# A change to a kernel

A Trainium2 kernel in raw Bass for eight cores. Each change is traced through the code before it is run; then its result is given, and at the end why.

## The inputs

From the reference program:

~~~python
kernel_name = 'mk_sandwich_d1_jaxref_1024_06d1b7'
~~~

The reference program's inputs, by name, type and shape, before any split over the cores:

~~~text
L0_attn_x: float32 [8, 2048, 1024]
L0_attn_in_proj_w: float32 [4096, 1024]
L0_attn_conv_w: float32 [2048, 1, 4]
L0_attn_conv_b: float32 [2048]
L0_attn_x_proj_w: float32 [33, 2048]
L0_attn_dt_proj_w: float32 [2048, 1]
L0_attn_dt_proj_b: float32 [2048]
L0_attn_A_log: float32 [2048, 16]
L0_attn_D: float32 [2048]
L0_attn_out_proj_w: float32 [1024, 2048]
L0_ffn_Wq: float32 [16, 1024, 64]
L0_ffn_Wk: float32 [16, 1024, 64]
L0_ffn_Wv: float32 [16, 8, 1024, 64]
L0_ffn_Wo: float32 [16, 8, 64, 1024]
L0_ffn_Wsel_v: float32 [16, 8, 1024]
L0_ffn_Wsel_o: float32 [16, 8, 1024]
L0_ffn_ln1_g: float32 [1024]
L0_ffn_ln1_b: float32 [1024]
L0_ffn_ln2_g: float32 [1024]
L0_ffn_ln2_b: float32 [1024]
L0_ffn_W1: float32 [1024, 4096]
L0_ffn_b1: float32 [4096]
L0_ffn_W2: float32 [4096, 1024]
L0_ffn_b2: float32 [1024]
~~~

## The kernel

This version passes the check below. Parts that the changes do not touch are left out, as marked.

~~~python
import numpy as np
import ml_dtypes
from contextlib import ExitStack
import concourse.bass as bass
import concourse.mybir as mybir
from concourse.bass_utils import run_bass_kernel_spmd
F32 = mybir.dt.float32
BF16 = mybir.dt.bfloat16
FP16 = mybir.dt.float16
AF = mybir.ActivationFunctionType
OP = mybir.AluOpType
AX = mybir.AxisListType
bf16 = ml_dtypes.bfloat16
S, D, DIN, NN = 2048, 1024, 2048, 16
ST, DC, KD = 16, 16, 8
TC, TW = 4, 512
HH, PP, EE, FF = 16, 64, 8, 4096
EPS = 1e-5
def _host_prep(inp):
# ... lines 20 to 24 left out
    aux["winp_x"] = t[:16].copy()
    aux["winp_z"] = t[16:].copy()
# ... lines 27 to 34 left out
    aux["alog"] = np.ascontiguousarray(
        alog.reshape(DC, 128, NN).transpose(1, 0, 2).reshape(128, DC * NN))
# ... lines 37 to 84 left out
def _build():
    nc = bass.Bass("TRN2", target_bir_lowering=False)
    def din(name, shape, dt=F32):
        return nc.dram_tensor(name, list(shape), dt, kind="ExternalInput").ap()
# ... lines 89 to 96 left out
    d_alog = din("alog", [128, DC * NN])
# ... lines 98 to 114 left out
    d_out = nc.dram_tensor("out", [S, D], F32, kind="ExternalOutput").ap()
    d_x1sp = nc.dram_tensor("x1_sp", [S, D], F32, kind="Internal").ap()
    d_xpd = nc.dram_tensor("xp_d", [65, S], BF16, kind="Internal").ap()
    d_asp = nc.dram_tensor("a_sp", [S, D], BF16, kind="Internal").ap()
    d_mhat = nc.dram_tensor("mhat_sp", [16, S], BF16, kind="Internal").ap()
    d_osp = nc.dram_tensor("o_sp", [16, 64, S], BF16, kind="Internal").ap()
    d_w1b = nc.dram_tensor("w1b", [32, 128, 1024], BF16, kind="Internal").ap()
# ... lines 122 to 127 stand in the diff
    ident_16 = nc.inline_tensor(np.eye(128, dtype=np.float16), name="ident16").ap()
    p2np = np.zeros((2, 128), dtype=bf16)
    p2np[0, :64] = 1
    p2np[1, 64:] = 1
# ... lines 132 to 138 left out
    sbt = lambda name, shape, dt: es.enter_context(nc.sbuf_tensor(name, list(shape), dt))
    c_convw = sbt("c_convw", [128, DC * 4], F32)
    c_convb = sbt("c_convb", [128, DC], F32)
    c_dskip = sbt("c_dskip", [128, DC], F32)
    c_dtw = sbt("c_dtw", [128, DC], F32)
    c_dtb = sbt("c_dtb", [128, DC], F32)
    c_A = sbt("c_A", [128, DC * NN], F32)
    c_id = sbt("c_id", [128, 128], BF16)
# ... lines 147 to 158 left out
    semn, cnt = {}, {}
    def mksem(*names):
        for n in names:
            semn[n] = es.enter_context(nc.semaphore(n))
            cnt[n] = 0
# ... lines 164 to 170 stand in the diff
        return cnt[name]
    def wge(eng, name, val):
        if val > 0:
            eng.wait_ge(semn[name], val)
    def dma(eng, qname, out, in_):
        eng.dma_start(out=out, in_=in_).then_inc(semn[qname], 16)
        cnt[qname] += 16
        return cnt[qname]
    def repl_ap(src_row_ap, width, off_elems=0, nparts=128):
        t0 = src_row_ap
        return bass.AP(t0.tensor, t0.offset + off_elems,
                       [[t0.ap[0][0], 1], [0, nparts], [1, width]])
    block = es.enter_context(nc.Block())
    @block.sync
    def _(sync):
        for dst, src in [(c_convw, d_convw), (c_convb, d_convb), (c_dskip, d_dskip),
                         (c_dtw, d_dtw), (c_dtb, d_dtb),
                         (c_id, ident_bf), (c_id16, ident_16), (c_p2, p2pat), (c_p16, p16pat),
                         (c_ones64, ones64), (c_b1, d_b1), (c_b2, d_b2row)]:
            dma(sync, "qc", dst[:], src)
    QS_CONST = cnt["qc"]
    @block.gpsimd
    def _(gp):
        dma(gp, "qga", c_A[:], d_alog)
    QG_ALOG = cnt["qga"]
    @block.scalar
    def _(s):
        wge(s, "qga", QG_ALOG)
        inc(s.activation(c_A[:], c_A[:], AF.Exp), "s")
    S_AEXP = cnt["s"]
    @block.vector
    def _(v):
        v.memset(c_eps[:], EPS)
        wge(v, "s", S_AEXP)
        inc(v.tensor_scalar(c_A[:], c_A[:], -1.0, None, op0=OP.mult), "v")
# ... lines 206 to 218 left out
    def _(sync):
        for g in range(4):
            buf = xga if g % 2 == 0 else xgb
            if g >= 2:
                wge(sync, "v", A_V0 + 3 * (g - 1))
            for i in range(4):
                sti = g * 4 + i
                dma(sync, "ax0" if g % 2 == 0 else "ax1", buf[:, i * D:(i + 1) * D],
                    d_x[sti * 128:(sti + 1) * 128, :])
    @block.vector
    def _(v):
        for g in range(4):
            buf = xga if g % 2 == 0 else xgb
            wge(v, "ax0" if g % 2 == 0 else "ax1", 16 * 4 * (g // 2 + 1))
            for i in range(4):
                last = v.tensor_reduce(stA["sum"][:, i:i + 1],
                                       buf[:, i * D:(i + 1) * D], axis=AX.X, op=OP.add)
# ... lines 236 to 238 left out
            for i in range(4):
                last = v.scalar_tensor_tensor(stA["var"][:, i:i + 1],
                                              stA["ssq"][:, i:i + 1], 1.0 / D,
                                              stA["m2"][:, i:i + 1],
                                              op0=OP.mult, op1=OP.subtract)
# ... lines 244 to 247 left out
            for i in range(4):
                last = v.tensor_scalar(xng[:, i * D:(i + 1) * D],
                                       buf[:, i * D:(i + 1) * D],
                                       stA["nm"][:, i:i + 1], stA["r"][:, i:i + 1],
                                       op0=OP.add, op1=OP.mult)
            inc(last, "v")
    @block.scalar
    def _(s):
        def evacA(g):
            wge(s, "t", A_T0 + g + 1)
            for j in range(8):
                last = s.copy(ln0T(j)[:, g * 512:(g + 1) * 512],
# ... lines 260 to 292 left out
    def _(t):
        wge(t, "qc", QS_CONST)
        for g in range(4):
            wge(t, "v", A_V0 + 3 * g + 3)
            if g >= 1:
                wge(t, "eps", A_E0 + g)
            for j in range(8):
                for i in range(4):
                    last = t.transpose(psT[:, (j * 4 + i) * 128:(j * 4 + i + 1) * 128],
                                       xng[:, i * D + j * 128: i * D + (j + 1) * 128],
                                       c_id[:])
            inc(last, "t")
# ... lines 305 to 309 left out
    sbb = lambda name, shape, dt: esSB.enter_context(nc.sbuf_tensor(name, list(shape), dt))
    wbufB = [sbb(f"wbufB{i}", [128, 1024], BF16) for i in range(2)]
    xsB = [sbb(f"xsB{i}", [128, 2051], F32) for i in range(2)]
    caccB = [sbb(f"caccB{i}", [128, 2048], F32) for i in range(2)]
    B_T0, B_S0, B_V0, B_E0 = (cnt["t"], cnt["s"], cnt["v"], cnt["eps"])
    @block.vector
    def _(v):
        v.memset(xsB[0][:, 0:3], 0.0)
        inc(v.memset(xsB[1][:, 0:3], 0.0), "v")
    B_VMEM = cnt["v"]
    @block.gpsimd
    def _(gp):
        wge(gp, "eps", A_EVAC_END)
        for m in range(16):
            if m >= 2:
                wge(gp, "t", B_T0 + m - 1)
            dma(gp, "bw0" if m % 2 == 0 else "bw1", wbufB[m % 2][:], d_winpx[m])
            dma(gp, "wzc", d_wzb[m], d_winpz[m])
    @block.tensor
    def _(t):
        for m in range(16):
            wge(t, "bw0" if m % 2 == 0 else "bw1", 16 * (m // 2 + 1))
            if m == 0:
                wge(t, "eps", A_EVAC_END)
            if m >= 2:
                wge(t, "eps", B_E0 + (m - 2) + 1)
            ps = psA if m % 2 == 0 else psB
            for n in range(4):
                for k in range(8):
                    last = t.matmul(ps[:, n * 512:(n + 1) * 512],
                                    wbufB[m % 2][:, k * 128:(k + 1) * 128],
                                    ln0T(k)[:, n * 512:(n + 1) * 512],
                                    start=(k == 0), stop=(k == 7))
            inc(last, "t")
    @block.scalar
    def _(s):
# ... lines 346 to 348 left out
        for m in range(16):
# ... lines 350 to 355 left out
            for n in range(4):
                last = s.copy(xsB[m % 2][:, 3 + n * 512: 3 + (n + 1) * 512],
# ... lines 358 to 364 left out
    def _(v):
        wge(v, "qc", QS_CONST)
        for m in range(16):
# ... lines 368 to 371 left out
            f = inc(v.tensor_scalar(ca[:], x0[:, 0:2048],
                                    c_convw[:, 4 * m: 4 * m + 1],
                                    c_convb[:, m:m + 1], op0=OP.mult, op1=OP.add), "vf")
            for kk in range(1, 4):
                wge(v, "vf", f)
                last = v.scalar_tensor_tensor(ca[:], x0[:, kk:kk + 2048],
                                              c_convw[:, 4 * m + kk: 4 * m + kk + 1],
                                              ca[:], op0=OP.mult, op1=OP.add)
                if kk < 3:
                    f = inc(last, "vf")
# ... lines 382 to 387 stand in the diff
        dma(gp, "qcx", xprojT_sb[:], d_xprojT)
    @block.tensor
    def _(t):
        wge(t, "qcx", 16)
        wge(t, "s", B_SILU_END)
        for n in range(4):
            ps = psA if n % 2 == 0 else psB
            if n == 0:
                wge(t, "eps", B_E0 + 16)
            if n >= 2:
                wge(t, "eps", C_E0 + (n - 2) + 1)
            for k in range(16):
                last = t.matmul(ps[0:65, 0:512],
                                xprojT_sb[:, k * 65:(k + 1) * 65],
                                xc_tile(k)[:, n * 512:(n + 1) * 512],
                                start=(k == 0), stop=(k == 15))
            inc(last, "t")
    @block.scalar
    def _(s):
        for n in range(4):
            wge(s, "t", C_T0 + n + 1)
            ps = psA if n % 2 == 0 else psB
            inc(s.copy(xp_sb[0:65, n * 512:(n + 1) * 512], ps[0:65, 0:512]), "eps")
    @block.sync
    def _(sync):
        for n in range(4):
            wge(sync, "eps", C_E0 + n + 1)
            dma(sync, "xps", d_xpd[:, n * 512:(n + 1) * 512],
                xp_sb[0:65, n * 512:(n + 1) * 512])
# ... lines 417 to 422 left out
    def _(t):
        wge(t, "eps", C_E0 + 4)
        for st in range(16):
            last = t.transpose(psBT[:, st * 16:(st + 1) * 16],
                               xp_sb[0:16, st * 128:(st + 1) * 128],
                               c_id[0:16, 0:16])
        inc(last, "t")
    @block.scalar
    def _(s):
        wge(s, "t", BT_T0 + 1)
        inc(s.copy(c_bT[:], psBT[:, 0:256]), "eps")
# ... lines 434 to 437 left out
    sbd = lambda name, shape, dt: esSD.enter_context(nc.sbuf_tensor(name, list(shape), dt))
    psD = lambda name, shape, dt: esSD.enter_context(nc.psum_tensor(name, list(shape), dt))
    NX, LAG, NH, NHC, NDA, NWO = 3, 8, 8, 4, 4, 4
    psX = psD("psX", [128, NX * TW], F32)
    psY = [psD(f"psY{i}", [128, TW], F32) for i in range(2)]
    psZ = psD("psZ", [128, TW], F32)
    psO = psD("psO", [128, 1024], F32)
    dtr_b = [sbd(f"dtr_b{i}", [128, TW], BF16) for i in range(2)]
    cb_sb = sbd("cb_sb", [128, NN * TW], BF16)
    diagB = [sbd(f"diagB{i}", [128, NN * 128], BF16) for i in range(8)]
    dtD = [sbd(f"dtD{i}", [128, TW], F32) for i in range(2)]
    daD = [sbd(f"daD{i}", [128, TW], F32) for i in range(NDA)]
    uD = [sbd(f"uD{i}", [128, TW], BF16) for i in range(2)]
# ... lines 451 to 456 stand in the diff
    woD = [sbd(f"woD{i}", [128, 1024], BF16) for i in range(NWO)]
    xrD = sbd("xrD", [128, D], F32)
    srcbD = sbd("srcbD", [128, D], BF16)
    bnD = sbd("bnD", [128, 12], F32)
    mvD = [sbd(f"mvD{i}", [128, 2], F32) for i in range(2)]
    lvD = [sbd(f"lvD{i}", [128, 1], F32) for i in range(2)]
    rD = [sbd(f"rD{i}", [128, 1], F32) for i in range(2)]
# ... lines 464 to 470 stand in the diff
    NTOK = TC * 4
    chunk = lambda di: slice((di // DC) * TW, (di // DC + 1) * TW)
    xch = lambda di: xc_tile(di % DC)[:, chunk(di)]
    OPQ, OPK = 60, 2
    ops = {}
    for i in range(NTOK - 4):
        base = (i // 4 + 1) * DC * NN + OPQ * (i % 4) + 20
        for k in range(16):
            ops.setdefault(base + OPK * k, []).append(("op", i, k))
        for nm, at in [("lnA", 33), ("xrm", 34), ("lnC", 36), ("lnD", 37), ("src", 39)]:
            ops.setdefault(base + at, []).append((nm, i, 0))
# ... lines 482 to 492 left out
    def op_pe(t, i, k):
        if k == 0:
# ... lines 495 to 497 left out
            if tail_buf(i) and j is None:
                wge(t, "scv", NG)
            if i % 4 == 0:
                wge(t, "gy", (i // 4 + 1) * DC)
# ... lines 502 to 508 left out
        inc(last, "ot")
    def stats_dve(v, src, b):
        v.bn_stats(bnD[:, 0:6], src[:, 0:512])
        wge(v, "vf", inc(v.bn_stats(bnD[:, 6:12], src[:, 512:1024]), "vf"))
# ... lines 513 to 519 left out
    def op_dve(v, nm, i):
        if nm == "lnA":
            wge(v, "ot", 16 * (i + 1))
            stats_dve(v, pso(i), 0)
        elif nm == "lnC":
            wge(v, "lns", 2 * i + 1)
            inc(v.scalar_tensor_tensor(xrt(i), pso(i), rD[0][:, 0:1], xrt(i),
                                       op0=OP.mult, op1=OP.add), "ln")
# ... lines 528 to 532 left out
    def op_act(s, nm, i):
# ... lines 534 to 538 left out
        elif nm == "src":
# ... lines 540 to 543 left out
            rstd_act(s, 1)
            inc(s.activation(srct(i), xrt(i), AF.Identity, scale=rD[1][:, 0:1],
                             bias=nmD[1][:, 0:1]), "lns")
    def dt_act(s, di):
# ... lines 548 to 561 stand in the diff
            wge(s, "gy", di - 1)
        inc(s.activation(szD[di % 2][:], psZ[:], AF.Silu), "szs")
    def ut_act(s, di):
        wge(s, "ut", di + 1)
# ... lines 566 to 578 stand in the diff
                            start=True, stop=True)
        inc(last, "ut")
    def z_pe(t, di):
        wge(t, "ute", di + 1)
        wge(t, f"wz{di % 2}", 16 * (di // 2 + 1))
        for k in range(8):
# ... lines 585 to 606 stand in the diff
    @block.vector
    def _(v):
# ... lines 609 to 623 stand in the diff
                        op_dve(v, nm, i)
                wge(v, "da", g + 1)
# ... lines 626 to 636 stand in the diff
                                         hcol[:, c0:c0 + 1],
                                         op0=OP.mult, op1=OP.add), "scv")
        for i in range(NTOK - 4, NTOK):
            for nm in ["lnA", "lnC", "lnD"]:
                op_dve(v, nm, i)
    @block.scalar
    def _(s):
        wge(s, "qc", QS_CONST)
# ... lines 645 to 651 stand in the diff
            if n == 1 and di + 1 < NDI:
                if (di + 1) % DC == 0:
                    tc1 = (di + 1) // DC
                    wge(s, f"dtr{tc1 % 2}", 16 * (tc1 // 2 + 1))
# ... lines 656 to 665 stand in the diff
            if n == 0:
                wge(s, "dts", di + 1)
            if g >= NDA:
                wge(s, "scv", g - NDA + 1)
            dc = di % DC
            inc(s.activation(daD[g % NDA][:], dtD[di % 2][:], AF.Exp,
                             scale=c_A[:, dc * NN + n: dc * NN + n + 1]), "da")
        for i in range(NTOK - 4, NTOK):
            for nm in ["xrm", "src"]:
                op_act(s, nm, i)
    @block.tensor
    def _(t):
        wge(t, "eps", BT_DONE)
        wge(t, "qc", QS_CONST)
        ut_pe(t, 0)
        for g in range(NG + LAG):
            di, n = g // NN, g % NN
            if g < NG:
                tc = di // DC
                if g % (DC * NN) == 0:
                    wge(t, "dg", 32 * (tc + 1))
                if n == 0:
                    wge(t, "ute", di + 1)
                if g >= NX:
                    wge(t, "scv", g - NX + 1)
# ... lines 691 to 696 left out
                inc(last, "bx")
                if n == 1:
                    z_pe(t, di)
                if n == 11 and di + 1 < NDI:
                    ut_pe(t, di + 1)
            gl = g - LAG
# ... lines 703 to 714 stand in the diff
                if nm == "op":
                    op_pe(t, i, k)
        for i in range(NTOK - 4, NTOK):
            for k in range(16):
                op_pe(t, i, k)
    @block.gpsimd
    def _(gp):
        def diag_gp(tc, sb, n2):
# ... lines 723 to 725 left out
            idb = bass.AP(c_id[:].tensor, c_id[:].offset, [c_id[:].ap[0], [0, 2], [1, 128]])
            bcol = bass.AP(c_bT[:].tensor, c_bT[:].offset + blk * 16 + n2 * 2,
                           [c_bT[:].ap[0], [1, 2], [0, 128]])
            inc(gp.tensor_tensor(o, idb, bcol, op=OP.mult), "dg")
        wge(gp, "qc", QS_CONST)
# ... lines 731 to 735 left out
        for p in range(NG // 2):
            tc = p // (DC * 8)
            if p % (DC * 8) == 0:
                if p == 0:
                    todo = ([("c", d_woutb[k], d_woutT[k]) for k in range(16)]
                            + [("pc", d_wob[4 * k:4 * k + 4], d_wo[4 * k:4 * k + 4])
                               for k in range(16)]
                            + [("pc", d_w1b[4 * k:4 * k + 4], d_w1[4 * k:4 * k + 4])
                               for k in range(8)]
                            + [("pc", d_w2b[4 * k:4 * k + 4], d_w2[4 * k:4 * k + 4])
                               for k in range(8)])
# ... lines 747 to 752 stand in the diff
                wge(gp, "ysp", p - NHC + 1)
            s0 = (2 * p) % NH
            inc(gp.tensor_tensor(hcD[p % NHC][:], h_band[:, s0 * TW:(s0 + 2) * TW],
                                 cb_sb[:, (p % 8) * 2 * TW:(p % 8 + 1) * 2 * TW],
                                 op=OP.mult), "hp")
# ... lines 758 to 760 left out
            if p % 8 == 5 and todo:
                q, o, i_ = todo.pop(0)
                if q == "c":
                    dma(gp, "woc", o, i_)
                else:
                    dma(gp, "pc", o, i_)
    @block.sync
    def _(sync):
        wge(sync, "xps", C_XP_DONE)
        def dtr_ld(tc):
            if tc >= 2:
                wge(sync, "dts", (tc - 1) * DC)
            dma(sync, f"dtr{tc % 2}", dtr_b[tc % 2][:],
                repl_ap(d_xpd[64:65, :], TW, off_elems=tc * TW))
        def cb_ld(tc, p):
            if tc >= 1:
                wge(sync, "hp", tc * DC * 8 - 8 + p + 1)
            r = d_xpd[32 + 2 * p:33 + 2 * p, :]
            dma(sync, CBS[p], cb_sb[:, p * 2 * TW:(p + 1) * 2 * TW].rearrange(
                "p (n w) -> p n w", n=2),
                bass.AP(r.tensor, r.offset + tc * TW,
                        [[0, 128], [S, 2], [1, TW]]))
        def wz_ld(di):
            if di >= 2:
# ... lines 785 to 790 stand in the diff
            if x < 16:
                wge(sync, "woc", 16 * 16)
            dma(sync, WOS[x % NWO], woD[x % NWO][:], d_woutb[x % 16])
        def xr_ld(i):
            j = prev_user(i)
            if j is not None:
# ... lines 797 to 803 stand in the diff
            wge(sync, "ln", 3 * i + 2)
            dma(sync, f"sx{i % 2}", d_x1sp[i * 128:(i + 1) * 128, :], xrt(i))
        def src_st(i):
            wge(sync, "lns", 2 * i + 2)
            dma(sync, f"ssr{i % 2}", d_srcsp[i * 128:(i + 1) * 128, :], srct(i))
        ev = []
        def at(key, fn, *args):
            ev.append((key, len(ev), fn, args))
        opg = {(i, k): g for g, l in ops.items() for nm, i, k in l if nm == "op"}
        for i in range(NTOK - 4, NTOK):
            for k in range(16):
                opg[(i, k)] = NG + 40 + (i - NTOK + 4) * 40 + 2 * k
        for tc in range(TC):
            at(tc * 256 - 200, dtr_ld, tc)
            for p in range(8):
# ... lines 819 to 824 stand in the diff
                prev = opg[((x - NWO) // 16, (x - NWO) % 16)] if x >= NWO else 0
                at(max(prev + 1, opg[(i, k)] - 40), wo_ld, x)
            l0 = opg[(i, 15)]
            at(l0 - 12, xr_ld, i)
            at(l0 + 8, x1_st, i)
            at(l0 + 11, src_st, i)
        for _, _, fn, args in sorted(ev, key=lambda e: (e[0], e[1])):
# ... lines 832 to 834 left out
    mksem("mh", "hr", "os0", "os1", "eq", "eqr", "eq0", "eq1", "eq2", "eq3", "fw0", "fw1", "hq", "oq0", "oq1", "po0", "po1", "ow0", "ow1",
# ... lines 836 to 846 left out
    srcre = [esEs.enter_context(nc.sbuf_tensor(f"srcreE{i}", [128, 2 * D], BF16))
# ... lines 848 to 850 left out
    def _(gp):
        wge(gp, "ot", 256)
        wge(gp, "ssr0", cnt["ssr0"])
        wge(gp, "ssr1", cnt["ssr1"])
        for st in range(16):
            if st >= 4:
                wge(gp, "s", E_S0 + st - 3)
            dma(gp, f"eq{st % 4}", srcre[(st // 2) % 2][:, (st % 2) * D:(st % 2 + 1) * D],
                d_srcsp[st * 128:(st + 1) * 128, :])
    @block.tensor
    def _(t):
        for st in range(16):
            wge(t, f"eq{st % 4}", 16 * (st // 4 + 1))
            if st >= 2:
                wge(t, "s", E_S0 + st - 1)
            src = srcre[(st // 2) % 2][:, (st % 2) * D:(st % 2 + 1) * D]
            half = (st % 2) * 1024
            for j in range(8):
                last = t.transpose(psE[:, half + j * 128: half + (j + 1) * 128],
                                   src[:, j * 128:(j + 1) * 128], c_id[:])
            inc(last, "t")
    @block.scalar
    def _(s):
        for st in range(16):
            wge(s, "t", E_T0 + st + 1)
            half = (st % 2) * 1024
            dst = bass.AP(act_a[:].tensor, act_a[:].offset + st * 128,
                          [act_a[:].ap[0], [S, 8], [1, 128]])
            inc(s.copy(dst, psE[:, half:half + 1024].rearrange(
                "p (j c) -> p j c", j=8)), "s")
# ... lines 881 to 890 left out
    def _(gp):
        wge(gp, "ot", 256)
        wge(gp, "t", F_T0)
        dma(gp, "qcx", wselF[0][:], d_wsel[0])
        dma(gp, "qcx", wselF[1][:], d_wsel[1])
        for m in range(16):
            if m >= 2:
                wge(gp, "t", F_T0 + 2 * (m - 1))
            QG_QK[m] = dma(gp, "fw0" if m % 2 == 0 else "fw1", wqkF[m % 2][:], d_wqk[m])
# ... lines 900 to 917 left out
    def _(s):
        for m in range(16):
            for half in range(2):
                hm = 2 * m + half
                wge(s, "t", F_T0 + hm + 1)
                for n in range(2):
                    nn = half * 2 + n
                    ps = psF1[:, (half * 2 + n) * 512:(half * 2 + n + 1) * 512]
                    last = s.copy(role(m)[:, nn * 512:(nn + 1) * 512], ps)
                inc(last, "s")
# ... lines 928 to 934 left out
    def _(sync):
        wge(sync, "t", F_T0)
        dma(sync, "eqr", cosR[:], d_cosr)
        dma(sync, "eqr", sinR[:], d_sinr)
# ... lines 939 to 941 left out
    def _(v):
        wge(v, "eqr", R_EQ)
        wge(v, "s", F_QK_EVAC)
        for ri, (a, b2) in enumerate([(0, 2), (1, 3), (4, 6), (5, 7)]):
            if ri >= 1:
                wge(v, "v", F2_VB + ri)
            inc(v.tensor_tensor(rsc[0][:], role(a), cosR[:], op=OP.mult), "vf")
            inc(v.tensor_tensor(rsc[1][:], role(a), sinR[:], op=OP.mult), "vf")
            f3 = inc(v.tensor_tensor(rsc[2][:], role(b2), sinR[:], op=OP.mult), "vf")
            wge(v, "vf", f3)
            f4 = inc(v.tensor_tensor(role(a), rsc[0][:], rsc[2][:], op=OP.subtract), "vf")
            wge(v, "vf", f4)
            f5 = inc(v.tensor_tensor(rsc[0][:], role(b2), cosR[:], op=OP.mult), "vf")
            wge(v, "vf", f5)
            inc(v.tensor_tensor(role(b2), rsc[1][:], rsc[0][:], op=OP.add), "v")
# ... lines 957 to 976 left out
    def _(t):
        wge(t, "qcx", G_QCX)
        for m in range(2):
            for n in range(4):
                ps = psF2[:, (n % 2) * 512:(n % 2) * 512 + 512]
                if 4 * m + n >= 2:
                    wge(t, "s", G_S0 + 4 * m + n - 1)
                for k in range(8):
                    last = t.matmul(ps, wselF[m][:, k * 128:(k + 1) * 128],
                                    srcT(k)[:, n * 512:(n + 1) * 512],
                                    start=(k == 0), stop=(k == 7))
                inc(last, "t")
    @block.scalar
    def _(s):
        wge(s, "v", F_ROPE_V)
        for m in range(2):
            gl = glv_f if m == 0 else glo_f
            sg = sgv_f if m == 0 else sgo_f
            for n in range(4):
                wge(s, "t", G_T0 + 4 * m + n + 1)
                ps = psF2[:, (n % 2) * 512:(n % 2) * 512 + 512]
                s.copy(gl[:, n * 512:(n + 1) * 512], ps)
                inc(s.activation(sg[:, n * 512:(n + 1) * 512], ps, AF.Sigmoid), "s")
# ... lines 1000 to 1002 left out
    def _(t):
        wge(t, "s", G_SEL_EVAC)
        rr = 0
        for srcten in [glv_f, glo_f, sgv_f]:
            for blk in range(2):
                if rr >= 2:
                    wge(t, "s", GT_S0 + rr - 1)
                half = (rr % 2) * 1024
                for i in range(8):
                    st = blk * 8 + i
                    last = t.transpose(psE[:, half + i * 128: half + (i + 1) * 128],
                                       srcten[:, st * 128:(st + 1) * 128], c_id[:])
                inc(last, "t")
                rr += 1
    @block.scalar
    def _(s):
        rr = 0
        for dstten in [glv_tm, glo_tm, sgv_tm]:
            for blk in range(2):
                wge(s, "t", GT_T0 + rr + 1)
                half = (rr % 2) * 1024
                inc(s.copy(dstten[:, blk * 1024:(blk + 1) * 1024],
                           psE[:, half:half + 1024]), "s")
                rr += 1
# ... lines 1027 to 1031 left out
    def _(v):
        wge(v, "s", GT_SEV)
        for (glt, mout) in [(glv_tm, None), (glo_tm, mo_tm)]:
            f1 = inc(v.tensor_reduce(gm1[:], g3(glt[:]), axis=AX.X, op=OP.max), "vf")
            wge(v, "vf", f1)
            m1b = bass.AP(gm1[:].tensor, gm1[:].offset,
# ... lines 1038 to 1040 left out
            f3 = inc(v.scalar_tensor_tensor(gsc[:], gsc[:], -1e30, glt[:],
                                            op0=OP.mult, op1=OP.add), "vf")
# ... lines 1043 to 1045 left out
            m2b = bass.AP(gm2[:].tensor, gm2[:].offset,
                          [gm2[:].ap[0], [1, 256], [0, 8]])
            if mout is None:
                f5 = inc(v.tensor_tensor(g3(gsc[:]), g3(glt[:]), m2b, op=OP.is_ge), "vf")
                wge(v, "vf", f5)
                inc(v.tensor_tensor(gv_tm[:], gsc[:], sgv_tm[:], op=OP.mult), "v")
# ... lines 1052 to 1056 left out
    def _(t):
        wge(t, "v", TK_V_END)
        for blk in range(2):
            if blk >= 2:
                wge(t, "s", MT_S0 + blk - 1)
            half = (blk % 2) * 1024
            for i in range(8):
                st = blk * 8 + i
                last = t.transpose(psE[:, half + i * 128: half + (i + 1) * 128],
                                   mo_tm[:, st * 128:(st + 1) * 128], c_id[:])
            inc(last, "t")
    @block.scalar
    def _(s):
        for blk in range(2):
            wge(s, "t", MT_T0 + blk + 1)
            half = (blk % 2) * 1024
            inc(s.copy(mo_f[:, blk * 1024:(blk + 1) * 1024],
                       psE[:, half:half + 1024]), "s")
    MT_SEV = cnt["s"]
    @block.vector
    def _(v):
        wge(v, "s", MT_SEV)
        inc(v.tensor_tensor(gvo_f[:], sgo_f[:], mo_f[:], op=OP.mult), "v")
    GVO_DONE = cnt["v"]
    esG.close()
    PC_ALL = cnt["pc"]
# ... lines 1083 to 1101 left out
    def _(sync):
        wge(sync, "v", GVO_DONE)
        for i in range(6):
            dma(sync, "eq", c_pat[i][:], pats[i].ap())
# ... lines 1106 to 1112 left out
        for i, (r, _) in enumerate(nrm_q):
# ... lines 1114 to 1118 left out
        for j, (r, _) in enumerate(nrm_k):
# ... lines 1120 to 1124 left out
        last = s.activation(nmk[0:16, :], nmk[0:16, :], AF.Ln)
        wge(s, "sf", inc(last, "sf"))
        last = s.activation(nmk[0:16, :], nmk[0:16, :], AF.Copy, scale=0.5)
# ... lines 1128 to 1131 left out
    def _(t):
        wge(t, "eq", N_EQ)
        for i, (r, pat) in enumerate(nrm_q + nrm_k):
            wge(t, "s", N_S0 + i + 1 + (1 if i >= 8 else 0))
            first, laststep = (i % 8 == 0), (i % 8 == 7)
            for n in range(4):
                out = bass.AP(psF1[:].tensor, psF1[:].offset + n * 512,
                              [[psF1[:].ap[0][0], 16], [1, 512]])
                last = t.matmul(out, c_pat[pat][:], sq_t[i % 2][:, n * 512:(n + 1) * 512],
                                start=first, stop=laststep)
            inc(last, "t")
    @block.vector
    def _(v):
        wge(v, "t", N_T0 + 16)
        inc(v.tensor_reduce(nmk[0:16, :], psF1[0:16, :], axis=AX.X, op=OP.max), "v")
        wge(v, "s", N_S0 + 18)
        inc(v.tensor_scalar(sq_t[0][0:16, :], nrm[32:48, :], -1.0, None,
                            op0=OP.mult), "v")
    N_MHAT_V = cnt["v"]
    @block.sync
    def _(sync):
        wge(sync, "v", N_MHAT_V)
        dma(sync, "mh", d_mhat, sq_t[0][0:16, :])
# ... lines 1155 to 1167 left out
    mksem("gt", "gs", "gl", "gv2", "og", "ov")
# ... lines 1169 to 1174 left out
    gtsc = lambda h, qc, grp: GT_H * h + 16 + 9 * qc + grp + 1
    gtav = lambda h, qc: GT_H * h + 16 + 9 * qc + 9
    gvg = lambda h, st: GV_H * h + st + 1
    gvo = lambda h, qc: GV_H * h + 16 + qc + 1
    gli = lambda h, qc: NQC * h + qc + 1
# ... lines 1180 to 1184 left out
    def _(gp):
# ... lines 1186 to 1199 left out
        for h in range(16):
            for qc in range(NQC):
                u = h * NQC + qc
                wge(gp, "gl", gli(h, qc))
# ... lines 1204 to 1206 left out
                OQ_TICK[h][qc] = dma(gp, "oq0" if u % 2 == 0 else "oq1",
# ... lines 1208 to 1213 left out
    def _(sync):
        wge(sync, "v", N_MHAT_V)
        wge(sync, "mh", 16)
        def o_spill(h):
            for qc in range(NQC):
                u = h * NQC + qc
                wge(sync, "gv2", G2_V0 + gvo(h, qc))
                OSP_TICK[u] = dma(sync, "os0" if u % 2 == 0 else "os1",
                                  d_osp[h, :, qc * QCW:(qc + 1) * QCW],
                                  ost2[u % 2][:])
        for h in range(16):
# ... lines 1225 to 1232 left out
            for (srt, r0, d0, nr) in src_q:
                dma(sync, "hq", qT_aug[d0:d0 + nr, :],
                    bass.AP(srt.tensor, srt.offset + r0 * srt.ap[0][0],
                            [[srt.ap[0][0], nr], [1, S]]))
            dma(sync, "hq", qT_aug[64:65, :], d_mhat[h:h + 1, :])
            for (srt, r0, d0, nr) in src_k:
                dma(sync, "hq", kT_aug[d0:d0 + nr, :],
                    bass.AP(srt.tensor, srt.offset + r0 * srt.ap[0][0],
# ... lines 1241 to 1246 left out
    def _(v):
        wge(v, "mh", 16)
        v.memset(kT_aug[64:65, :], 1.0)
        inc(v.memset(v_aug[:].rearrange("p (t c) -> p t c", c=66)[:, :, 64:65], 1.0),
            "v")
    G_ONES_V = cnt["v"]
    @block.tensor
    def _(t):
        wge(t, "v", G_ONES_V)
        for h in range(16):
# ... lines 1257 to 1271 left out
            for qc in range(NQC):
                for grp in range(8):
                    gq = 8 * qc + grp
# ... lines 1275 to 1324 left out
    def _(v):
        wge(v, "s", GT_SEV)
        for h in range(16):
            if h >= 1:
                wge(v, "gt", G2_T0 + GT_H * h)
            for st in range(16):
# ... lines 1331 to 1341 left out
                with nc.allow_low_precision(reason="8-term expert sum, fp32 internal"):
                    vgr[0] = inc(v.tensor_reduce(v_aug[:, st * 66: st * 66 + 64],
                                        vg.rearrange("p (a e) -> p a e", e=8),
                                        axis=AX.X, op=OP.add), "gv2")
            for qc in range(NQC):
                u = h * NQC + qc
                wge(v, "gt", G2_T0 + gtav(h, qc))
                wge(v, "oq0" if u % 2 == 0 else "oq1", OQ_TICK[h][qc])
                if u >= 2:
                    wge(v, "os0" if u % 2 == 0 else "os1", OSP_TICK[u - 2])
                po64 = bass.AP(psF2[:].tensor, psF2[:].offset + (qc % 2) * 512,
                               [[psF2[:].ap[0][0], 64], [1, QCW]])
                inc(v.tensor_tensor(ost2[u % 2][:], po64, rlb[u % 2][:],
                                    op=OP.mult), "gv2")
    G_HEADS_V = cnt["gv2"]
    esH1.close()
    mksem("e2v", "e2s", "e2t", "e3s", "ht", "hs", "hv", "ar", "xr2",
# ... lines 1359 to 1362 left out
    pairst = lambda slot: bass.AP(xc_a[:].tensor, xc_a[:].offset + 9 * HW2 + slot * S,
# ... lines 1364 to 1384 left out
    def _(gp):
        wge(gp, "pc", PC_ALL)
# ... lines 1387 to 1408 left out
    def _(sync):
# ... lines 1410 to 1418 left out
        for sh in range(2):
            for u in range(64):
                g = sh * 64 + u
                h, pr = u // 4, u % 4
                if pr == 0:
# ... lines 1424 to 1426 left out
                    dma(sync, "hq", bass.AP(ostack.tensor, ostack.offset,
                                            [[ostack.ap[0][0], 64], [1, HW2]]), srcap)
                    dma(sync, "hq", bass.AP(ostack.tensor,
                                            ostack.offset + 64 * ostack.ap[0][0],
# ... lines 1431 to 1434 left out
                PO_TICK[sh][u] = dma(
                    sync, "po0" if g % 2 == 0 else "po1", pairst(g % 2),
                    bass.AP(gvo_f[:].tensor,
                            gvo_f[:].offset + (h * 8 + 2 * pr) * gvo_f[:].ap[0][0],
                            [[gvo_f[:].ap[0][0], 2], [1, S]]))
    @block.tensor
    def _(t):
        wge(t, "gv2", G_HEADS_V)
        for sh in range(2):
            for r in range(8):
                for ui in range(8):
# ... lines 1446 to 1453 left out
                    for n in range(2):
                        last = t.matmul(
                            psF2[:, n * 512:(n + 1) * 512], c_p2[:],
                            bass.AP(pst.tensor,
                                    pst.offset + sh * HW2 + n * 512,
# ... lines 1459 to 1480 left out
    def epi_v(v, i):
# ... lines 1482 to 1485 left out
        inc(v.tensor_tensor(acc, acc, srcrl[b][:], op=OP.add), "e2v")
# ... lines 1487 to 1489 left out
        inc(v.tensor_reduce(epO["sum"][:, b:b + 1], acc, axis=AX.X,
                            op=OP.add), "e2v")
        wge(v, "e2s", 3 * i + 2)
        inc(v.scalar_tensor_tensor(epO["var"][:, b:b + 1],
                                   epO["ssq"][:, b:b + 1], 1.0 / D,
                                   epO["m2"][:, b:b + 1],
                                   op0=OP.mult, op1=OP.subtract), "e2v")
# ... lines 1497 to 1500 left out
        fmn = inc(v.tensor_scalar(sjunk[:], acc, epO["nm"][:, b:b + 1],
                                  epO["r"][:, b:b + 1],
                                  op0=OP.add, op1=OP.mult), "vf")
        wge(v, "vf", fmn)
        fg = inc(v.tensor_tensor(sjunk[:], sjunk[:], g1b[:], op=OP.mult), "vf")
        wge(v, "vf", fg)
        last = v.tensor_tensor(aln_tm[i % 8][:], sjunk[:], b1b[:], op=OP.add)
# ... lines 1508 to 1510 left out
    def _(v):
        wge(v, "hq2", 32)
        for sh in range(2):
            for r in range(8):
                for ui in range(8):
# ... lines 1516 to 1522 left out
                    inc(v.tensor_tensor(o2sl(ui)[:, :], ostack[:, :],
                                        psF2[:], op=OP.mult), "ov")
                for st8 in range(8):
# ... lines 1526 to 1532 left out
                    if r == 0:
                        inc(v.tensor_scalar(acc, ps, 1.0, None, op0=OP.mult), "ov")
                    else:
                        inc(v.tensor_tensor(acc, acc, ps, op=OP.add), "ov")
            for s8 in range(8):
                epi_v(v, sh * 8 + s8)
    def epi_aevac(s, j):
        wge(s, "e2t", j + 1)
        half = (j % 2) * 1024
        dst = bass.AP(act_a[:].tensor, act_a[:].offset + j * 128,
                      [act_a[:].ap[0], [S, 8], [1, 128]])
        inc(s.copy(dst, psE[:, half:half + 1024].rearrange(
# ... lines 1545 to 1568 left out
    def _(t):
        wge(t, "ov", ovO2(127))
        for i in range(16):
            wge(t, "e2v", 5 * i + 4)
            if i >= 2:
                wge(t, "e3s", i - 1)
            half = (i % 2) * 1024
            for j in range(8):
                last = t.transpose(psE[:, half + j * 128: half + (j + 1) * 128],
                                   aln_tm[i % 8][:, j * 128:(j + 1) * 128], c_id[:])
            inc(last, "e2t")
# ... lines 1580 to 1604 left out
    def _(gp):
        for sh in range(2):
            for r in range(4):
                ri = sh * 4 + r
                if ri == 0:
                    wge(gp, "og", ogSt(1, 7, 7))
                else:
                    wge(gp, "ht", htW2(*( (ri - 1) // 4, (ri - 1) % 4, 1, 3)))
                for m in range(8):
                    dma(gp, "hw0", w1sl(m)[:, :], d_w1b[r * 8 + m])
                HW_TICK[ri] = cnt["hw0"]
    HQ2_MARK = {}
    @block.sync
    def _(sync):
        wge(sync, "e2t", 16)
        dma(sync, "hq2", b2b[:], repl_ap(d_b2r, D))
        HQ2_MARK["b2b"] = cnt["hq2"]
        dma(sync, "hq2", g2b[:], repl_ap(d_lng2, D))
        dma(sync, "hq2", b2gb[:], repl_ap(d_lnb2, D))
        HQ2_MARK["all"] = cnt["hq2"]
# ... lines 1625 to 1688 left out
        last = s.activation(epH["lv"][:, b:b + 1], epH["var"][:, b:b + 1],
                            AF.Ln, bias=c_eps[:])
# ... lines 1691 to 1701 left out
        last = s.activation(epH["lv2"][:, b:b + 1], epH["var2"][:, b:b + 1],
                            AF.Ln, bias=c_eps[:])
# ... lines 1704 to 1707 left out
    def _(s):
        wge(s, "pc", PC_ALL)
# ... lines 1710 to 1729 left out
    def epi_f2v(v, i):
# ... lines 1731 to 1734 left out
        inc(v.tensor_tensor(slot, slot, arl[b][:], op=OP.add), "f2v")
# ... lines 1736 to 1738 left out
        inc(v.tensor_reduce(epH["sum"][:, b:b + 1], slot, axis=AX.X,
                            op=OP.add), "f2v")
        wge(v, "f2s", 6 * i + 2)
        inc(v.scalar_tensor_tensor(epH["var"][:, b:b + 1],
                                   epH["ssq"][:, b:b + 1], 1.0 / D,
                                   epH["m2"][:, b:b + 1],
                                   op0=OP.mult, op1=OP.subtract), "f2v")
        wge(v, "f2s", 6 * i + 3)
        fmn = inc(v.tensor_scalar(sjunk[:], slot, epH["nm"][:, b:b + 1],
                                  epH["r"][:, b:b + 1],
                                  op0=OP.add, op1=OP.mult), "vf")
        wge(v, "vf", fmn)
        fg = inc(v.tensor_tensor(sjunk[:], sjunk[:], g2b[:], op=OP.mult), "vf")
        wge(v, "vf", fg)
        fb = inc(v.tensor_tensor(sjunk[:], sjunk[:], b2gb[:], op=OP.add), "vf")
        wge(v, "vf", fb)
        inc(v.tensor_reduce(epH["sum2"][:, b:b + 1], sjunk[:], axis=AX.X,
                            op=OP.add), "f2v")
        wge(v, "f2s", 6 * i + 5)
        inc(v.scalar_tensor_tensor(epH["var2"][:, b:b + 1],
                                   epH["ssq2"][:, b:b + 1], 1.0 / D,
                                   epH["m22"][:, b:b + 1],
                                   op0=OP.mult, op1=OP.subtract), "f2v")
# ... lines 1762 to 1765 left out
        fo = inc(v.tensor_scalar(outb[b][:], sjunk[:], epH["nm2"][:, b:b + 1],
                                 epH["r2"][:, b:b + 1],
                                 op0=OP.add, op1=OP.mult), "vf")
        wge(v, "vf", fo)
        wge(v, "xr2", X1_TICK[i])
        inc(v.tensor_tensor(outb[b][:], outb[b][:], x1rl[b][:], op=OP.add),
# ... lines 1772 to 1774 left out
    def _(v):
# ... lines 1776 to 1778 left out
        for sh in range(2):
            for r in range(4):
                for sc in range(2):
                    for stl in range(4):
# ... lines 1783 to 1786 left out
                        if r == 0:
# ... lines 1788 to 1790 left out
                            inc(v.tensor_tensor(slot, ps, b2b[:], op=OP.add), "hv")
                        else:
                            inc(v.tensor_tensor(slot, slot, ps, op=OP.add), "hv")
            for s8 in range(8):
                epi_f2v(v, sh * 8 + s8)
    @block.sync
# ... lines 1797 to 1803 stand in the diff
            wge(sync, nm, cnt[nm])
        wge(sync, "f2v", cnt["f2v"])
    esH.close()
    esE.close()
# ... lines 1808 to 1819 left out
~~~

## The check

Each version is built for the chip and then run in the instruction-level simulator with its race detector on. The run must end, and the outputs must be finite and agree with the reference within bounds. A version can fail by a data race, a semaphore race, a deadlock, NaN or inf, wrong values, a read of memory that it has not written, or a refusal by the build. The simulator fills memory that was never written with NaN and refuses most reads of bytes that still belong to an earlier tile. The race detector takes semaphore waits and drains, with what follows from them, as order. Queue order serves between TensorE's matmuls and transposes, except in the row-tile case below; on another engine it does not order a compute instruction's write after an earlier compute instruction's read, whatever the distance. It also counts as data races, when nothing orders them, two engines on one PSUM bank and 32-partition quadrant, reads included; two matmuls from different row tiles of one tiling mode into one bank and quadrant; and two Pool instructions in which different Q7 cores both read or both write the same 16 partitions, the cores being counted from each operand's start partition. A wait on an engine's compute instruction covers its earlier compute instructions. Most reads of SBUF or PSUM bytes last written under another tensor's name are refused, padding included.

## Change 1, to the kernel above

~~~diff
--- before.py
+++ after.py
@@ -122,6 +122,7 @@
     d_w2b = nc.dram_tensor("w2b", [32, 128, 1024], BF16, kind="Internal").ap()
     d_wzb = nc.dram_tensor("wzb", [16, 128, 1024], BF16, kind="Internal").ap()
     d_woutb = nc.dram_tensor("woutb", [16, 128, 1024], BF16, kind="Internal").ap()
+    d_dd = nc.dram_tensor("dd_sp", [16, 128, 384], BF16, kind="Internal").ap()
     d_wob = nc.dram_tensor("wob", [64, 128, 1024], BF16, kind="Internal").ap()
     d_srcsp = nc.dram_tensor("src_sp", [S, D], BF16, kind="Internal").ap()
     ident_bf = nc.inline_tensor(np.eye(128, dtype=bf16), name="identbf").ap()
@@ -164,7 +165,7 @@
     mksem("qc", "qga", "qcx", "ax0", "ax1", "bw0", "bw1", "gb",
           "wz0", "wz1", "wo0", "wo1", "wo2", "xps", "sx0", "sx1",
           "t", "v", "s", "eps", "vf", "sf",
-          "dts", "da", "scv", "zt", "szs", "gy", "ot", "wzc", "woc", "pc")
+          "dts", "da", "scv", "zt", "szs", "gy", "ot", "wzc", "woc", "pc", "ddw", "ddv")
     def inc(inst, name, k=1):
         inst.then_inc(semn[name], k)
         cnt[name] += k
@@ -382,6 +383,31 @@
             inc(last, "v")
     xprojT_sb = sbb("xprojT_sb", [128, 16 * 65], BF16)
     xp_sb = sbb("xp_sb", [128, S], BF16)
+    dpart = [sbb(f"dpart{j}", [128, DC], BF16) for j in range(3)]
+    dres = [sbb(f"dres{j}", [128, DC], F32) for j in range(2)]
+    ddA = sbb("ddA", [128, DC * 384], BF16)
+    @block.gpsimd
+    def _(gp):
+        wge(gp, "qc", QS_CONST)
+        src = c_dskip[:]
+        for j in range(3):
+            wge(gp, "ddv", inc(gp.tensor_copy(dpart[j][:], src), "ddv"))
+            if j < 2:
+                wge(gp, "ddv", inc(gp.tensor_tensor(dres[j][:], src, dpart[j][:],
+                                                    op=OP.subtract), "ddv"))
+                src = dres[j][:]
+        for j in range(3):
+            o = ddA[:].rearrange("p (d j c) -> p d j c", d=DC, j=3)[:, :, j, :]
+            idb = bass.AP(c_id[:].tensor, c_id[:].offset, [c_id[:].ap[0], [0, DC], [1, 128]])
+            dcol = bass.AP(dpart[j][:].tensor, dpart[j][:].offset,
+                           [dpart[j][:].ap[0], [1, DC], [0, 128]])
+            inc(gp.tensor_tensor(o, idb, dcol, op=OP.mult), "ddv")
+    DDV = cnt["ddv"]
+    @block.sync
+    def _(sync):
+        wge(sync, "ddv", DDV)
+        dma(sync, "ddw", d_dd.rearrange("d p c -> p d c"),
+            ddA[:].rearrange("p (d c) -> p d c", d=DC))
     C_T0, C_E0 = cnt["t"], cnt["eps"]
     @block.gpsimd
     def _(gp):
@@ -451,6 +477,7 @@
     uT = [sbd(f"uT{i}", [128, TW], BF16) for i in range(2)]
     h_band = sbd("h_band", [128, NH * TW], FP16)
     hcD = [sbd(f"hcD{i}", [128, 2 * TW], FP16) for i in range(NHC)]
+    ddD = [sbd(f"ddD{i}", [128, 384], BF16) for i in range(2)]
     szD = [sbd(f"szD{i}", [128, TW], BF16) for i in range(2)]
     hcol = sbd("hcol", [128, DC * NN], F32)
     wzD = [sbd(f"wzD{i}", [128, 1024], BF16) for i in range(2)]
@@ -464,7 +491,7 @@
     nmD = [sbd(f"nmD{i}", [128, 1], F32) for i in range(2)]
     CBS = [f"cb{p}" for p in range(8)]
     WOS = [f"wo{i}" for i in range(NWO)]
-    mksem("dtr0", "dtr1", "ln2", "bx", "hp", "ysp", "uu", "ut", "ute", "y1s", "dg", "hz",
+    mksem("dtr0", "dtr1", "dd0", "dd1", "bx", "hp", "ysp", "uu", "ut", "ute", "sk", "dg", "hz",
           "ssr0", "ssr1", "xr0", "xr1", "ln", "lns", *CBS, "wo3")
     NDI = TC * DC
     NG = NDI * NN
@@ -548,14 +575,11 @@
         dt = dtD[di % 2]
         if di >= 2:
             wge(s, "da", (di - 1) * NN)
+            wge(s, "uu", di - 1)
         wge(s, "sf", inc(s.activation(dt[:], dtr_b[(di // DC) % 2][:], AF.Exp,
                                       scale=c_dtw[:, di % DC:di % DC + 1],
                                       bias=c_dtb[:, di % DC:di % DC + 1]), "sf"))
         inc(s.activation(dt[:], dt[:], AF.Ln, bias=1.0), "dts")
-    def dtps_act(s, di):
-        wge(s, "dts", di + 1)
-        wge(s, "szs", di)
-        inc(s.copy(psZ[:], dtD[di % 2][:]), "ln2")
     def silu_act(s, di):
         wge(s, "zt", di + 1)
         if di >= 2:
@@ -566,13 +590,15 @@
         if di >= 2:
             wge(s, "bx", (di - 1) * NN)
         inc(s.copy(uT[di % 2][:], psZ[:]), "ute")
-    def u_dve(v, di):
-        wge(v, "ln2", di + 1)
+    def u_gp(gp, di):
+        wge(gp, "dts", di + 1)
         if di >= 2:
-            wge(v, "ut", di - 1)
-        inc(v.tensor_tensor(uD[di % 2][:], xch(di), psZ[:], op=OP.mult), "uu")
+            wge(gp, "ut", di - 1)
+        inc(gp.tensor_tensor(uD[di % 2][:], xch(di), dtD[di % 2][:], op=OP.mult), "uu")
     def ut_pe(t, di):
         wge(t, "uu", di + 1)
+        if di >= 1:
+            wge(t, "szs", di)
         for sb in range(4):
             last = t.matmul(psZ[:, sb * 128:(sb + 1) * 128],
                             uD[di % 2][:, sb * 128:(sb + 1) * 128], c_id[:],
@@ -585,22 +611,25 @@
             last = t.matmul(psZ[:], wzD[di % 2][:, k * 128:(k + 1) * 128],
                             ln0T(k)[:, chunk(di)], start=(k == 0), stop=(k == 7))
         inc(last, "zt")
-    def y_dve(v, di, part):
-        if part == 0:
-            wge(v, "ysp", 8 * (di + 1))
-            inc(v.scalar_tensor_tensor(psY[di % 2][:], xch(di),
-                                       c_dskip[:, di % DC:di % DC + 1], psY[di % 2][:],
-                                       op0=OP.mult, op1=OP.add), "y1s")
-        else:
-            wge(v, "y1s", di + 1)
-            wge(v, "szs", di + 1)
-            inc(v.tensor_tensor(xch(di), szD[di % 2][:], psY[di % 2][:], op=OP.mult), "gy")
-    def carry_dve(v, g4):
-        wge(v, "scv", g4)
+    def skip_pe(t, di):
+        if di >= 2:
+            wge(t, "gy", di - 1)
+        wge(t, f"dd{di % 2}", 16 * (di // 2 + 1))
+        for j in range(3):
+            last = t.matmul(psY[di % 2][:], ddD[di % 2][:, j * 128:(j + 1) * 128],
+                            xch(di), start=(j == 0), stop=False)
+        inc(last, "sk")
+    def y_dve(v, di):
+        wge(v, "ysp", 8 * (di + 1))
+        wge(v, "szs", di + 1)
+        inc(v.tensor_tensor(xch(di), szD[di % 2][:], psY[di % 2][:], op=OP.mult), "gy")
+    NCARRY = (NG - DC * NN) // 4
+    def carry_act(s, g4):
+        wge(s, "scv", g4)
         n0 = (g4 - 4) % NN
         dc = ((g4 - 4) // NN) % DC
         s0 = (g4 - 4) % NH
-        inc(v.tensor_copy(
+        inc(s.copy(
             hcol[:, dc * NN + n0:dc * NN + n0 + 4],
             h_band[:].rearrange("p (n w) -> p n w", n=NH)[:, s0:s0 + 4, TW - 1:TW]
             .squeeze(2)), "hz")
@@ -609,15 +638,11 @@
         wge(v, "eps", BT_DONE)
         wge(v, "qc", QS_CONST)
         inc(v.memset(hcol[:], 0.0), "hz")
-        u_dve(v, 0)
+        wge(v, "hz", 1)
         for g in range(NG + 14):
             di, n = g // NN, g % NN
-            if g % 4 == 1 and 5 <= g <= NG:
-                carry_dve(v, g - 1)
-            if n == 8 and di + 1 < NDI:
-                u_dve(v, di + 1)
-            if n in (12, 13) and di >= 1:
-                y_dve(v, di - 1, n - 12)
+            if n == 12 and di >= 1:
+                y_dve(v, di - 1)
             if g < NG:
                 for nm, i, k in ops.get(g, []):
                     if nm != "op":
@@ -626,11 +651,8 @@
                 wge(v, "bx", g + 1)
                 if g >= NH:
                     wge(v, "hp", (g - NH) // 2 + 1)
+                    wge(v, "hz", 1 + min((g - NH) // 4 + 1, NCARRY))
                 c0 = (di % DC) * NN + n
-                if di < DC:
-                    wge(v, "hz", 1)
-                else:
-                    wge(v, "hz", 1 + (((di - DC) * NN + n) // 4 + 1))
                 inc(v.tensor_tensor_scan(h_band[:, (g % NH) * TW:(g % NH + 1) * TW],
                                          daD[g % NDA][:],
                                          psX[:, (g % NX) * TW:(g % NX + 1) * TW],
@@ -645,7 +667,6 @@
         wge(s, "v", V_ADONE)
         wge(s, "dtr0", 16)
         dt_act(s, 0)
-        dtps_act(s, 0)
         ut_act(s, 0)
         for g in range(NG):
             di, n = g // NN, g % NN
@@ -656,10 +677,10 @@
                 dt_act(s, di + 1)
             if n == 5:
                 silu_act(s, di)
-            if n == 7 and di + 1 < NDI:
-                dtps_act(s, di + 1)
             if n == 14 and di + 1 < NDI:
                 ut_act(s, di + 1)
+            if g % 4 == 3 and 4 <= g - 3 <= 4 * NCARRY:
+                carry_act(s, g - 3)
             for nm, i, k in ops.get(g, []):
                 if nm != "op":
                     op_act(s, nm, i)
@@ -703,12 +724,12 @@
             if gl >= 0 and gl % 2 == 1:
                 dl, p = gl // NN, gl // 2
                 wge(t, "hp", p + 1)
-                if p % 8 == 0 and dl >= 2:
-                    wge(t, "gy", dl - 1)
+                if p % 8 == 0:
+                    skip_pe(t, dl)
                 for j in range(2):
                     last = t.matmul(psY[dl % 2][:], c_id16[:],
                                     hcD[p % NHC][:, j * TW:(j + 1) * TW],
-                                    start=(p % 8 == 0 and j == 0),
+                                    start=False,
                                     stop=(p % 8 == 7 and j == 1))
                 inc(last, "ysp")
             for nm, i, k in ops.get(g, []):
@@ -747,6 +768,10 @@
                 pieces = [(tc + 1, sb, n2) for n2 in range(8) for sb in range(4)]
                 if tc >= 1:
                     wge(gp, "bx", tc * DC * NN)
+            if p == 0:
+                u_gp(gp, 0)
+            if p % 8 == 2 and p // 8 + 1 < NDI:
+                u_gp(gp, p // 8 + 1)
             wge(gp, f"cb{p % 8}", 16 * (tc + 1))
             wge(gp, "scv", 2 * p + 2)
             if p >= NHC:
@@ -785,6 +810,11 @@
                 wge(sync, "zt", di - 1)
             wge(sync, "wzc", 16 * 16)
             dma(sync, f"wz{di % 2}", wzD[di % 2][:], d_wzb[di % DC])
+        def dd_ld(di):
+            if di >= 2:
+                wge(sync, "sk", di - 1)
+            wge(sync, "ddw", 16)
+            dma(sync, f"dd{di % 2}", ddD[di % 2][:], d_dd[di % DC])
         def wo_ld(x):
             if x >= NWO:
                 wge(sync, "ot", x - NWO + 1)
@@ -797,7 +827,6 @@
                 wge(sync, f"sx{j % 2}", 16 * (j // 2 + 1))
                 wge(sync, "lns", 2 * j + 2)
             elif tail_buf(i):
-                wge(sync, "hz", NG // 4)
                 wge(sync, "hp", NG // 2)
             dma(sync, f"xr{i % 2}", xrt(i), d_x[i * 128:(i + 1) * 128, :])
         def x1_st(i):
@@ -819,6 +848,7 @@
                 at(tc * 256 - 16 + 2 * p + 4 if tc else -150 + p, cb_ld, tc, p)
         for di in range(NDI):
             at((di - 2) * 16 + 4 if di >= 2 else -160 + di, wz_ld, di)
+            at((di - 2) * 16 + 12 if di >= 2 else -140 + di, dd_ld, di)
         for i in range(NTOK):
             for k in range(16):
                 x = i * 16 + k
@@ -1797,7 +1827,7 @@
     def _(sync):
         for nm in ["qc", "qga", "qcx", "ax0", "ax1", "bw0", "bw1",
                    "wz0", "wz1", *WOS, *CBS, "xps", "sx0", "sx1", "dtr0", "dtr1",
-                   "ssr0", "ssr1", "xr0", "xr1", "wzc", "woc",
+                   "ssr0", "ssr1", "xr0", "xr1", "wzc", "woc", "ddw", "dd0", "dd1",
                    "eq", "fw0", "fw1", "hq", "oq0", "oq1", "po0", "po1",
                    "ow0", "ow1", "hw0", "hw1", "hq2", "ar", "xr2", "asp",
                    "outq0", "outq1", "pc", "hr"]:
~~~

### Trace

1. Hunks in order.
- DRAM `d_dd` [16,128,384] BF16; semaphores `ddw`, `ddv`.
- B scope (`sbb`): `dpart`, `dres`, `ddA`; Pool splits `c_dskip` into three BF16 parts and builds diagonals; sync stores `ddA` to `d_dd` on `ddw`.
- D scope: `ddD` x2 (1536 bytes); semaphores `dd0`, `dd1`, `sk` come in, `ln2`, `y1s` go.
- `dt_act` gains a `uu` wait; `dtps_act` goes; `u_dve` becomes `u_gp`; `ut_pe` gains `szs`.
- `skip_pe` starts each psY group; `y_dve` is one step; the carry moves to ScalarE with `NCARRY`; the scan's `hz` waits change.
- Sync gets `dd_ld`; `xr_ld` loses its `hz` wait; the final list gains the DMA semaphores.

2. The splitting on Pool. Copy dpart0, subtract to dres0, copy dpart1, subtract to dres1, copy dpart2: each increments `ddv` and is waited for (1 to 5). Three multiplies then give 6, 7, 8, so `DDV` = 8. The multiplies write disjoint `j` columns, and every operand starts at partition 0, so each core keeps its own partitions. `idb` is [128,16,128], `dcol` is [128,16,128], and `o` matches. `c_dskip` is covered by `wge(gp, "qc", QS_CONST)`. All operands are SBUF, legal for Pool.

3. The store: `wge(sync, "ddv", DDV)`, then 16 runs of 768 bytes per partition. `dd_ld` waits `ddw` 16 before reading `d_dd`. That closes the DRAM read after write, but a second question stays: who waits until the DMA has finished reading `ddA` before those SBUF bytes serve again? Step 8 takes it up.

4. `psZ` and u. Order for one di: `ut_pe` writes psZ, `ut_act` reads it (`ute`), `z_pe` waits `ute` di+1, `silu_act` waits `zt` and gives `szs`, and the next `ut_pe` waits `szs` di. For di=1 that is `szs` 1, after silu(0). The psZ cycle closes without `ln2`. `u_gp(di)` waits `dts` di+1 and, from di=2, `ut` di-1, which is the transpose of uD's former user. `dt_act(di)` waits `uu` di-1, so the Pool read of dtD at di-2 is done. Pool runs u(0) at p=0 and u(1) at p=2; PE asks for `uu` 2 at g=11. Pool at p=2 needs only `scv` 4 from the preceding pair, so there is no cycle. In the middle, u(32) sits at p=250 and PE asks at g=507. The last, u(63), sits at p=498, and PE asks at g=1003.

5. psY. `skip_pe(dl)` runs at gl=16dl+1, waits `gy` dl-1 for dl>=2, and its j=0 matmul has start=True; the later ones use start=False and accumulate in the same bank. The first y group therefore no longer needs start. `y_dve` waits `ysp` 8(di+1), a later PE instruction than the skip, so the skip's read of `xch` is finished before `y_dve` overwrites it. It has one PSUM input and one SBUF input. The last call is at g=1036 (di=64, n=12), inside NG+14=1038. `szD` reuse stays under `gy` di-1.

6. `dd_ld(di)` for di>=2 has key 16(di-2)+12 and waits `sk` di-1, given by PE near g=16(di-2)+9. `skip_pe(2)` needs dd0 at 32, at PE g=41, while the load has key 12. No cycle appears. For di=63 the key is 988 and the use is at g=1017.

7. Carry. NCARRY=(1024-256)/4=192. ScalarE at g=7 does g4=4: waits `scv` 4, reads slots 0..3, `hz` becomes 2. Scan g=8 overwrites slot 0 and waits 1+min(1,192)=2, the right carry. Scan g=256 reads hcol column 0: it waits 1+63, more than the 2 needed. Scan g=1023 waits 193, and needs carry 767//4+1=192, which is 193. The last carry, g4=768, runs at g=771. Does ScalarE stall on itself? g=7 needs scans 0..3, whose exponentials were issued earlier. The overwrite of hcol follows the scans that read it, through `scv`. The `hz` wait dropped in `xr_ld` is implied by `hp` NG/2, since the late scans behind it waited for `hz` 193.

8. Back to `ddA`. B offsets, from its base: wbufB 4096, xsB 16408, caccB 16384, xprojT_sb 2080, xp_sb 4096 give 43064; dpart 96 and dres 128 give 43288; `ddA` takes 12288, to 55576. D from its base: dtr_b to 2048, cb_sb to 18432, diagB to 51200, dtD to 55296. The close of `esSB` is among the left-out lines. Yet the listed D tensors reach about 107000 bytes, and beside 16 x 4096 of xc and 8 x 4096 of ln0T that makes about 205300. The old B scope of 43064 could not stay live under the roughly 208 KiB usable that the Trainium skill gives in "SBUF — State Buffer". So D reuses B's bytes: `ddA` underlies part of diagB[6], diagB[7] and all of dtD. Padding of some bytes does not change this.

9. Who orders the DMA's read of `ddA` before the first dtD write? ScalarE in D waits `v` V_ADONE and `dtr0` 16, then `dt_act(0)` writes dtD[0]. `dtr_ld(0)` has key -200, its only earlier wait in that block being `xps`; `dd_ld(0)`, the first taker of `ddw`, has key -140. So `dtr0` can reach 16 with `ddw` never waited for. `xps` and `dtr0` are later DMAs of the same issuer. The skill's "DMA: Bandwidth & Descriptors" says completion is not FIFO per issuing engine, so neither covers the earlier store. Even read completion within one ring orders nothing across the 16 engines.

10. Could an unseen line close it? `ddw` is a new name, and every added use is in the diff: the store, `dd_ld`, and the final list. Unchanged lines cannot wait on it. Pool's diag writes into diagB[6] and [7] have no wait of their own on it either. PE or DVE waits carry no `ddw` knowledge before `dd_ld` completes.

11. Weighing: arithmetic, PSUM handover, carry and semaphore counts hold. The one open place is the write of dtD and diagB over `ddA` while its store to `d_dd` may still be reading; no semaphore orders the pair on any schedule. The forecast is a data race between that DMA read and an early D write. The remaining doubt is the exact placement, and whether the detector lets a later DMA of the same queue cover an earlier one.

Verdict before the run: it fails with a data race (chance of passing: 27 in 100).

### Result

The version passed the check. It also gave the right result on a Trainium2 chip.

## Why change 1 passed

A near version failed with a data race:

~~~text
RaceCondition: Single-core race (core 0)
READ(hcol) without proper synchronization with prior op WRITE(hcol) which is DVE instruction #117, but this READ is only synchronized with DVE instructions through #116.
Prior Instruction I-1452 : DVE Memset out=[dt.float32@hcol_set:[[256, 128], [1, 256]]] mode=Const constant=0  update:S[hz]++1
[cut]
~~~

From that version to this one:

~~~diff
--- before.py
+++ after.py
@@ -639,4 +639,5 @@
         wge(v, "qc", QS_CONST)
         inc(v.memset(hcol[:], 0.0), "hz")
+        wge(v, "hz", 1)
         for g in range(NG + 14):
             di, n = g // NN, g % NN
~~~

The change takes out the scan's waits on `hz` for early trips. The old code had `if di < DC: wge(v, "hz", 1)` before each scan of the first 256 trips, so the scan waited for `inc(v.memset(hcol[:], 0.0), "hz")` on its own engine. The new wait, `wge(v, "hz", 1 + min((g - NH) // 4 + 1, NCARRY))`, sits under `if g >= NH`, so scans 0 to 7 have none. They read `hcol[:, c0:c0 + 1]` as initial value. The single `wge(v, "hz", 1)` placed after the memset covers them. Without it the near version failed: the message names READ(hcol) against the DVE Memset of `hcol` that updates `hz`. The reader is not named; likely it is the scan at g=0.

The rule comes from the message and a skill page: on VectorE, neither queue order nor the DRAIN makes a read after a write safe. Whether the near version goes wrong on a chip was not run.

Later trips hold too. Scan 8 waits `hz` 2, which is the carry of slots 0 to 3. Scan 256 waits 64, and its read of hcol column 0 needs 2. Scan 1023 waits 193, which is the memset plus 192 carries, the last of them issued at g=771.

The trace in hindsight. Step 7 began its `hz` check at g=7 and scan 8. It never asked what orders scans 0 to 7 after the memset. Step 1 also missed the added `wge(v, "hz", 1)`.

Steps 9 to 11 were wrong to say that no semaphore orders the pair on any schedule. The skill page on DMA says that within one queue of one engine a later descriptor's completion guarantees that earlier ones have finished reading. The hazard on `ddA` is such a read. The store and the `dtr0` load both go from sync, and both have 128 as slowest dimension, so each uses 16 engines. "Completion is not FIFO" was applied here although both DMAs use the same 16 engines. Once ScalarE sees `dtr0` at 16, the read of `ddA` under dtD is over on every engine, by that page. For Pool's writes to diagB[6] and diagB[7] the wait is that of `u_gp(gp, 0)` on `dts` 1, which ScalarE gives after its wait on `dtr0`. The passing run reports no race there, but how the simulator orders the pair is not shown. Step 8 also left out `daD[0]`: by its own offsets `ddA` ends at 55576 and `dtD` at 55296, so the last 280 bytes of `ddA` lie under `daD[0]`, which ScalarE writes after the same wait on `dtr0`.

To carry over. When per-trip semaphore waits on VectorE are narrowed to later trips, check that the first trips still wait for the same engine's memset of what they read. For SBUF reused after a DMA read it, check whether a later DMA on the same queue and the same engines has been waited for.
